# A change to a kernel

A Trainium2 kernel in raw Bass. Each change is traced through the code before it is run; then its result is given, and at the end why.

## The inputs

From the reference program:

~~~python
kernel_name = 'mk_gps_d2_gnn_r16_65ac3d'
~~~

The reference program's inputs, by name, type and shape:

~~~text
x: float32 [1250, 768]
src: int32 [21250]
dst: int32 [21250]
L0_gnn_W1: float32 [768, 768]
L0_gnn_a_src1: float32 [4, 192]
L0_gnn_a_dst1: float32 [4, 192]
L0_gnn_b1: float32 [768]
L0_gnn_W2: float32 [768, 768]
L0_gnn_a_src2: float32 [4, 192]
L0_gnn_a_dst2: float32 [4, 192]
L0_gnn_b2: float32 [768]
L0_mix_qkv_w: float32 [2304, 768]
L0_mix_qkv_b: float32 [2304]
L0_mix_proj_w: float32 [768, 768]
L0_mix_proj_b: float32 [768]
L0_mix_rf: float32 [256, 96]
L0_ffn_router_w: float32 [4, 768]
L0_ffn_router_b: float32 [4]
L0_ffn_w1: float32 [4, 768, 1536]
L0_ffn_b1: float32 [4, 1536]
L0_ffn_w2: float32 [4, 1536, 768]
L0_ffn_b2: float32 [4, 768]
L0_ffn_ln_g: float32 [768]
L0_ffn_ln_b: float32 [768]
L1_gnn_W1: float32 [768, 768]
L1_gnn_att_src1: float32 [768]
L1_gnn_att_dst1: float32 [768]
L1_gnn_b1: float32 [768]
L1_gnn_W2: float32 [768, 768]
L1_gnn_att_src2: float32 [768]
L1_gnn_att_dst2: float32 [768]
L1_gnn_b2: float32 [768]
L1_mix_Wq: float32 [768, 768]
L1_mix_bq: float32 [768]
L1_mix_Wk: float32 [768, 768]
L1_mix_bk: float32 [768]
L1_mix_Wv: float32 [768, 768]
L1_mix_bv: float32 [768]
L1_mix_Wo: float32 [768, 768]
L1_mix_bo: float32 [768]
L1_ffn_router_w: float32 [8, 768]
L1_ffn_w1: float32 [8, 128, 768]
L1_ffn_w2: float32 [8, 768, 128]
~~~

## The kernel

This version passes the check below. Parts that the changes do not touch are left out, as marked.

~~~python
import concourse.bass as bass
from concourse import mybir
from contextlib import ExitStack
F32 = mybir.dt.float32
BF16 = mybir.dt.bfloat16
U16 = mybir.dt.uint16
I32 = mybir.dt.int32
U32 = mybir.dt.uint32
ALU = mybir.AluOpType
ACT = mybir.ActivationFunctionType
AX = mybir.AxisListType.X
N, D = 1250, 768
T, NT = 125, 10
# ... lines 14 to 30 left out
H0, C0 = 4, 192
# ... lines 32 to 39 left out
def front(layer):
    if layer > 1:
        seq = [("h", (t, 0)) for t in range(NT)] + [("asrow", 0)]
        for t in range(NT):
            seq.append(("h", (t, 1)))
            seq += {3: [("rows", 0), ("step", 0)], 7: [("step", 1)]}.get(t, [])
        return seq
    if layer == 0:
# ... lines 48 to 65 stand in the diff
    def turned(stage, groups=range(3)):
        A.extend(("tr", stage, g, k) for g in groups for k in range(KD))
    def gat(layer):
        heads = H0 if layer < 2 else 1
        def rows(h):
            A.extend(("p", layer, h, i, q) for i in range(2) for q in range(3))
        for what, i in front(layer):
            if what == "h":
                A.append(("h", layer) + i)
            elif what in ("s", "turned_s"):
                A.append((what, i))
            elif what == "asrow":
                A.extend(("asrow", layer, i, q) for q in range(3))
            elif what == "rows":
                rows(i)
        if heads > 1:
            A.append(("pt", layer))
            V.extend(("acc", layer, h, b) for h in range(heads) for b in range(5))
        elif layer == 2:
            for g in range(5):
                V.extend((("acc", 2, g, 0), ("sum", g), ("acc", 2, g, 1), ("acc", 2, g, 2)))
        else:
            V.extend(("acc", layer, g, i) for g in range(5) for i in range(4))
    turned("ln0", range(5))
    keys = [("key", i) for i in range(NKEY)]
    def some_keys(n):
        for _ in range(n):
            V.append(keys.pop(0))
    for half in range(2):
        for t in range(NT):
            V.append(("v", t, half))
            some_keys(KEYS_BESIDE[half * NT + t])
    def qk(b):
        for i, x in enumerate("kq"):
            for c in range(3):
                V.append((x, b, c))
# ... lines 102 to 104 left out
    for h in range(MH):
        A.extend(("pk", h, i) for i in range(5))
        A.extend(("pq", h, m, c) for m in range(2) for c in range(3))
        V.append(("kv", h))
        if h in BLOCK_AFTER:
            qk(BLOCK_AFTER[h])
        V.extend(("num", h, i) for i in range(2))
# ... lines 112 to 128 stand in the diff
    for g in range(3):
        for k in range(KD):
            (A, V)[k % 2].append(("tr", "lnf", g, k))
    V.append(("logits",))
    for u in range(11):
        if u < 10:
            A.extend(("f1", u, i) for i in range(6))
        if u > 0:
            V.extend(("f2", u - 1, i) for i in range(4))
    turned("ln1", (0,))
    A.extend(("q1", m, 0) for m in range(KD))
    turned("ln1", (1, 2))
    A.extend(("q1", m, c) for c in (1, 2) for m in range(KD))
    V.extend(("k1", p, i) for p in range(5) for i in "bca")
    V.extend(("v1", t, half) for t in range(2) for half in range(2))
    V.extend(("v1", p, i) for p in range(1, 5) for i in "bca")
    V.extend(("kv1", i) for i in range(2))
    V.extend(("n1", t, i) for t in range(NT) for i in range(2))
    turned("mix1")
    V.extend(("proj1", t, half) for t in range(NT) for half in range(2))
# ... lines 149 to 151 left out
    A.extend(("g1", 0, i) for i in range(4))
    turned("lng", (2,))
    V.extend(("router", c) for c in range(3))
    V.append(("router_turned",))
    A.extend(("g1", 1, i) for i in range(4))
    V.append(("imp",))
    for c in range(6):
        if 1 < c < 5:
            A.extend(("g1", c, i) for i in range(4))
        if c == 0:
            V.append(("gates_turned",))
            V.extend(("gb", 0, i) for i in range(4))
        if c > 0:
            V.extend(("g2", c - 1, i) for i in (range(4) if c == 1 else "bca"))
    return V, A
def gps_kernel(nc, w, out):
    V_LIST, A_LIST = plan()
    V_AT = {name: i for i, name in enumerate(V_LIST)}
    A_AT = {name: i for i, name in enumerate(A_LIST)}
# ... lines 171 to 176 stand in the diff
    XMID0, X1, X2, XMID1, X3 = range(5)
    ctx = ExitStack()
    with ctx:
        def sem(name):
            return ctx.enter_context(nc.semaphore(name))
        ARENA = 53200
        arena = ctx.enter_context(nc.sbuf_tensor("arena", [128, ARENA], F32))
# ... lines 184 to 186 left out
        def mem(at, *shape):
            n = 1
            for s in shape:
                n *= s
            assert at + n <= ARENA, (at, shape)
            v = arena[:, at:at + n]
            if len(shape) == 1:
                return v
            names = "abcd"[:len(shape)]
            return v.rearrange(f"p ({' '.join(names)}) -> p {' '.join(names)}",
                               **{k: s for k, s in zip(names[1:], shape[1:])})
        XT_AT, B_AT, C_AT, D_AT = 0, 7500, 15260, 22940
        W_AT = D_AT + 6250
        F_AT = W_AT + KD * (D + 8)
        ROW_AT = ARENA - 6 * D
        K_AT = ROW_AT - 952
        XT = mem(XT_AT, KD, N)
# ... lines 204 to 209 left out
        ROW = [mem(ROW_AT + i * D, D) for i in range(6)]
        used = [K_AT]
        def small(*shape):
# ... lines 213 to 217 left out
            assert used[0] <= ROW_AT
            return mem(at, *shape) if shape else None
        IDENT = small(128)
# ... lines 221 to 227 left out
        ASC, ADC = SC2[:, 0], SC2[:, 1]
# ... lines 229 to 243 left out
        GATE = small(2)
        CO = small(16)
        IS = small(2, 4)
        B1C = small(2, HM)
        RW0 = small(KD, 4)
        RZ2 = small(2, 3, 2)
        BC = [small(KD) for _ in range(2)]
# ... lines 251 to 256 stand in the diff
        AT = mem(B_AT, KD, N)
        QK_AT = F_AT
        QKW = [mem(QK_AT + i * 1536, 2, KD, 128) for i in range(2)]
        QT, KT, SQ1, SQ2 = (mem(QK_AT + 3072 + i * N, N) for i in range(4))
        SQ3 = ROW[1][:, 0:500]
        PQ = mem(QK_AT + 8072, 2, N)
# ... lines 263 to 285 left out
        CS = [mem(F_AT + 4608, N), mem(F_AT + 4608 + N, N), mem(C_AT + 6250, N)]
        COUNTS = [arena[:, at:at + N].bitcast(U16).rearrange("p (a b) -> p a b", a=2)
                  for at in (F_AT + 7108, ROW_AT + N, ROW_AT + 2 * N)]
        SLOT_M = [mem(F_AT + 8358 + i * D, D) for i in range(2)]
        ZERO = in_d(N)
        QT3, KT3 = ZERO, in_d(N)
# ... lines 292 to 295 left out
        ET4 = [mem(F_AT + i * N, N) for i in range(4)]
        ET1 = [mem(F_AT + i * 2500, NT, 250) for i in range(2)]
        E2_AT = F_AT + 5000
        E24 = [mem(E2_AT + i * N, N) for i in range(2)]
        E21 = mem(E2_AT, NT, 250)
        SUMS = [arena[:, ROW_AT + (2 + i) * D:ROW_AT + (3 + i) * D].bitcast(BF16)[:, 0:N] for i in range(2)]
        PROW_0 = [[mem(F_AT + 7500, N), mem(B_AT + 6360, N)], [mem(B_AT + 3860 + i * N, N) for i in range(2)]]
        SCT = mem(F_AT, N)
        PROW_1 = [[mem(F_AT + 7500 + (2 * s + i) * N, N) for i in range(2)] for s in range(2)]
        PROWS = [PROW_0, PROW_1, PROW_1, PROW_1]
        ASROW_0 = [mem(C_AT + 6250, N), mem(ROW_AT, N)]
        ASROW_1 = [mem(F_AT + 12500, N), mem(F_AT + 3750, N)]
        ASROWS = [ASROW_0, ASROW_1, ASROW_1, ASROW_1]
        TURNED = [mem(C_AT + 6250, 2, 250), mem(C_AT + 6750, 2, 250), mem(F_AT + 11536, 2, 250)]
        WSUM = [ROW[3][:, i * 250:(i + 1) * 250] for i in range(2)]
# ... lines 311 to 331 left out
        QT1 = mem(D_AT, KD, N)
# ... lines 333 to 339 left out
        XS = [mem(D_AT + KD * N + i * 1500, 4, 3, T) for i in range(2)]
        assert D_AT + KD * N + 3000 <= F_AT
# ... lines 342 to 365 left out
        LGT = mem(B_AT, N)
        GATE_ROWS = mem(B_AT + N, T)
        GATE_B = [mem(at, 2, E1, T) for at in (B_AT + 1400, B_AT + 3400, B_AT + 5400, C_AT)]
        v_filled, a_filled = sem("v_filled"), sem("a_filled")
        v_drained, a_drained = sem("v_drained"), sem("a_drained")
# ... lines 371 to 385 left out
        mask_saved = sem("mask_saved")
        max_done = sem("maxima_made")
        b1_loaded, lt8_made = sem("b1_loaded"), sem("lt8_made")
        neg_loaded, ct_loaded = [sem(f"neg_loaded{i}") for i in range(5)], sem("ct_loaded")
        norm_row_made = sem("norm_row_made")
        wa_made, wa_kept = sem("score_weights_made"), sem("score_weights_kept")
        gw_loaded = [sem(f"gat_weight_loaded{i}") for i in range(4)]
# ... lines 393 to 398 stand in the diff
        et_made, et_used = sem("weights_made"), sem("weights_used")
        et_summed, xt_made = sem("weights_summed"), sem("next_input_made")
        y_loaded = [sem(f"tiles_loaded{i}") for i in range(5)]
        y_stored = [sem(f"tiles_stored{i}") for i in range(5)]
        pooled, routed, gate_exp = sem("pooled"), sem("experts_chosen"), sem("gate_exp")
        idx_made = sem("expert_index_made")
        rw_loaded = sem("router_loaded")
# ... lines 406 to 427 left out
        def _(pe):
            count = {"V": 0, "A": 0}
            def fill(ring, name):
                at, banks, drained = (V_AT, BANKS_V, v_drained) if ring == "V" else (A_AT, BANKS_A, a_drained)
                i = at[name]
                assert i == count[ring], (name, i, count[ring])
                count[ring] += 1
                if i >= len(banks):
                    pe.wait_ge(drained, i - len(banks) + 1)
                return banks[i % len(banks)]
            def ring_of(stage, k):
                return "V" if stage == "lnf" and k % 2 else "A"
            def mm(o, lhsT, rhs, start, stop, share=False):
                return pe.matmul(o, lhsT, rhs, start=start, stop=stop, skip_group_check=share)
            def turn(stage, source, ready, groups=range(3), table=TG):
                for g in groups:
                    t0, n = table[g]
                    for k in range(KD):
                        ready(t0 + n - 1)
                        ring = ring_of(stage, k)
                        b = fill(ring, ("tr", stage, g, k))
                        for i in range(n):
                            last = pe.transpose(b[:, i * T:(i + 1) * T], source[0:T, t0 + i, k * 128:(k + 1) * 128],
                                                IDENT[0:T, 0:T])
                        last.then_inc(v_filled if ring == "V" else a_filled, 1)
            def turned(stage, g=2):
                pe.wait_ge(a_drained, A_AT[("tr", stage, g, KD - 1)] + 1)
            def natural_product(ring, name, weight, n, xt, blocks=KD, n0=0, tile=0):
                b = fill(ring, name)
# ... lines 457 to 459 left out
                last.then_inc(v_filled if ring == "V" else a_filled, 1)
# ... lines 461 to 467 left out
            def key_rows():
                i = keys.pop(0)
                pe.wait_ge(keys_made, 1)
                b = fill("V", ("key", i))
                for j in range(min(KEYG, EC - i * KEYG)):
                    c = i * KEYG + j
                    last = pe.transpose(b[0:T, j * T:(j + 1) * T], KEY[0:T, c:c + 1].to_broadcast([T, T]),
                                        IDENT[0:T, 0:T])
# ... lines 476 to 485 left out
            def qk(blk):
                pe.wait_ge(qkw_loaded[blk % 2], 48 * (blk // 2 + 1))
                for i, x in ((1, "k"), (0, "q")):
                    for c, (n0, n) in enumerate(CH):
                        b = fill("V", (x, blk, c))
# ... lines 491 to 499 left out
            for h in range(MH):
# ... lines 501 to 503 left out
                for i in range(5):
                    b = fill("A", ("pk", h, i))
# ... lines 506 to 508 left out
                    last.then_inc(a_filled, 1)
                pe.wait_ge(folded, 6 * blk + 6)
                for m in range(2):
                    for c, (n0, n) in enumerate(CH):
                        b = fill("A", ("pq", h, m, c))
                        mm(b[:, 0:n], RFT[:, m * 128:(m + 1) * 128], qt[:, n0:n0 + n],
                           True, True).then_inc(a_filled, 1)
                pe.wait_ge(a_drained, A_AT[("pk", h, 4)] + 1)
                pe.wait_ge(v_ones, 1)
                pe.wait_ge(v_drained, V_AT[("v", NT - 1, 1)] + 1)
                b = fill("V", ("kv", h))
# ... lines 520 to 526 left out
                pe.wait_ge(a_drained, A_AT[("pq", h, 1, 2)] + 1)
                pe.wait_ge(v_drained, V_AT[("kv", h)] + 1)
                for i in range(2):
                    b = fill("V", ("num", h, i))
# ... lines 531 to 541 left out
            def mask(j):
                pe.wait_ge(count_summed, j + 1)
                for g, (t0, n) in enumerate(TG):
                    b = fill("V", ("mask", j, g))
                    for i in range(n):
                        last = pe.transpose(b[0:T, i * T:(i + 1) * T], CS[j % 3][0:T, (t0 + i) * T:(t0 + i + 1) * T],
                                            IDENT[0:T, 0:T])
                    last.then_inc(v_filled, 1)
            def column_rows(name, col):
                for q, (t0, n) in enumerate(TG):
                    b = fill("A", name + (q,))
                    for i in range(n):
                        last = pe.transpose(b[:, i * T:(i + 1) * T], col[0:T, t0 + i:t0 + i + 1].to_broadcast([T, 128]),
                                            IDENT[0:T, 0:T])
                    last.then_inc(a_filled, 1)
            pe.wait_ge(wa_made, 1)
            pe.wait_ge(h_ones, 1)
# ... lines 559 to 574 stand in the diff
                scores = 2 * heads
                beside = scores if layer != 1 else 0
                pe.wait_ge(wa_made, layer + 1)
                pe.wait_ge(h_ones, (2, 3, 4, 4)[layer])
                for what, i in front(layer):
                    if what == "asrow":
                        pe.wait_ge(as_made, layer + 1)
                        column_rows(("asrow", layer, i), ASC[:, i, :])
                    elif what == "h":
# ... lines 584 to 586 left out
                        natural_product("A", ("h", layer) + i, weight, HALF + beside * (1 - half), XT,
                                        n0=half * HALF + (scores if half else scores - beside), tile=t)
                    elif what == "s":
                        n0, n = CH[i]
                        b = fill("A", ("s", i))
                        for k in range(KD):
                            last = mm(b[0:2 * H0, 0:n], WS8[:, k, 0:2 * H0], XT[:, k, n0:n0 + n], k == 0, k == KD - 1)
                        last.then_inc(a_filled, 1)
                    elif what == "turned_s":
                        pe.wait_ge(a_drained, A_AT[("s", 2)] + 1)
                        b = fill("A", ("turned_s", 0))
                        for t in range(NT):
                            last = pe.transpose(b[0:T, t * 2 * H0:(t + 1) * 2 * H0], SCT[0:2 * H0, t * T:(t + 1) * T],
                                                IDENT[0:2 * H0, 0:2 * H0])
                        last.then_inc(a_filled, 1)
                    elif what == "rows":
                        rows(layer, i)
            def turned_columns(layer):
                pe.wait_ge(p_made, (layer + 1) * H0)
                b = fill("A", ("pt", layer))
                n = (H0 - 1) * NT
                for i, col in enumerate((P1C, P2C)):
                    last = pe.transpose(b[0:n, i * T:(i + 1) * T], col[0:T, 1:H0, :].rearrange("p a b -> p (a b)"),
                                        IDENT[0:T, 0:T])
                last.then_inc(a_filled, 1)
            def gat4(layer):
                gat_front(layer)
                turned_columns(layer)
                pe.wait_ge(a_drained, A_AT[("h", layer, NT - 1, 1)] + 1)
                for h in range(H0):
                    banks = [None] * 5
                    for j in range(NT):
                        n = (layer * H0 + h) * NT + j
                        pe.wait_ge(et_made, n + 1)
                        for t in range(NT):
                            if j == 0 and t % 2 == 0:
                                banks[t // 2] = fill("V", ("acc", layer, h, t // 2))
# ... lines 624 to 630 left out
            def rows(layer, h, parts=range(2)):
                pe.wait_ge(p_made, (0, H0, 2 * H0, 2 * H0 + 1)[layer] + h + 1)
                for i in parts:
                    column_rows(("p", layer, h, i), (P1C, P2C)[i][:, h, :])
            def gat1_turned():
                gat_front(2)
                pe.wait_ge(a_drained, A_AT[("h", 2, NT - 1, 1)] + 1)
                for g in range(5):
                    pe.wait_ge(et_made, 80 + g + 1)
                    for i in range(3):
                        b = fill("V", ("acc", 2, g, i))
# ... lines 642 to 647 left out
                        if i == 0:
                            pe.wait_ge(et_summed, g + 1)
                            b = fill("V", ("sum", g))
                            mm(b[:, 0:250], ONES[0:T, 0:1].to_broadcast([T, 128]), WSUM[g % 2][0:T],
                               True, True).then_inc(v_filled, 1)
            def gat1(layer):
                gat_front(layer)
                pe.wait_ge(a_drained, A_AT[("h", layer, NT - 1, 1)] + 1)
                for g in range(5):
                    pe.wait_ge(et_made, 80 + (layer - 2) * 5 + g + 1)
                    for tt in range(2):
                        for p in range(2):
                            b = fill("V", ("acc", layer, g, 2 * tt + p))
# ... lines 661 to 673 left out
            mm(b[:, 0:4], ONES[:, 0:1].to_broadcast([128, 128]), POOLC[:, 0:4], True, True).then_inc(v_filled, 1)
            for u in range(11):
                if u < 10:
                    e, c = divmod(u, 5)
                    for i in range(6):
# ... lines 679 to 688 left out
                        last.then_inc(a_filled, 1)
# ... lines 690 to 700 left out
            def q1(c):
                n0, n = CH[c]
                for m in range(KD):
# ... lines 704 to 706 left out
                    last.then_inc(a_filled, 1)
# ... lines 708 to 777 left out
            def up1(c, parts=range(4)):
                pe.wait_ge(gw1_loaded, 16)
                for i in parts:
# ... lines 781 to 786 left out
                    last.then_inc(a_filled, 1)
# ... lines 788 to 838 left out
            for c in range(6):
                if 1 < c < 5:
                    up1(c)
                if c == 0:
                    pe.wait_ge(gates_made, 1)
                    b = fill("V", ("gates_turned",))
                    pe.transpose(b[0:NT * E1, 0:T], GG[0:T].rearrange("p a b -> p (a b)"),
                                 IDENT[0:T, 0:T]).then_inc(v_filled, 1)
# ... lines 847 to 854 left out
                if c > 0:
# ... lines 856 to 863 left out
                    for i in range(4):
                        tt, half = divmod(i, 2)
                        b = fill("V", ("g2", c - 1, i))
# ... lines 867 to 870 left out
            assert count == {"V": len(V_LIST), "A": len(A_LIST)}
        @block.scalar
        def _(act):
            count = [0]
            own = [0]
            def bank(name):
                i = A_AT[name]
                assert i == count[0], (name, i, count[0])
                count[0] += 1
                return BANKS_A[i % ABANKS]
            def turn(stage, into, bias=None, groups=range(3), table=TG):
                for g in groups:
                    t0, n = table[g]
                    for k in range(KD):
                        act.wait_ge(a_filled, A_AT[("tr", stage, g, k)] + 1)
                        b = bank(("tr", stage, g, k))
                        o, i = into[:, k, t0 * T:(t0 + n) * T], b[:, 0:n * T]
                        if bias is None:
                            act.activation(o, i, ACT.Copy).then_inc(a_drained, 1)
                        else:
                            act.activation(o, i, ACT.Relu, bias=bias[:, k:k + 1]).then_inc(a_drained, 1)
# ... lines 892 to 928 left out
            for h in range(MH):
                for i in range(5):
                    act.wait_ge(a_filled, A_AT[("pk", h, i)] + 1)
                    b = bank(("pk", h, i))
                    act.activation(PK[0:T, 2 * i:2 * i + 2, :].rearrange("p a b -> p (a b)"), b[0:T, 0:2 * RF],
                                   ACT.Exp).then_inc(a_drained, 1)
                for m in range(2):
                    for c, (n0, n) in enumerate(CH):
                        act.wait_ge(a_filled, A_AT[("pq", h, m, c)] + 1)
                        b = bank(("pq", h, m, c))
                        act.activation(PQ[:, m, n0:n0 + n], b[:, 0:n], ACT.Exp).then_inc(a_drained, 1)
# ... lines 940 to 942 left out
            def rows(layer, h, parts=range(2)):
                for i in parts:
                    for q, (t0, n) in enumerate(TG):
                        act.wait_ge(a_filled, A_AT[("p", layer, h, i, q)] + 1)
                        b = bank(("p", layer, h, i, q))
                        act.activation(PROWS[layer][h % 2][i][:, t0 * T:(t0 + n) * T], b[:, 0:n * T],
                                       ACT.Copy).then_inc(a_drained, 1)
# ... lines 950 to 955 stand in the diff
                    act.wait_ge(prow_loaded[h % 2], 32 * (2 * layer + (h + 1) // 2) if h % 2 else 32 * (layer + 1))
                m = n - 4
                if m >= 0:
                    ml, mh, mj = m // (H0 * NT), m // NT % H0, m % NT
                    if mj < NT - 1:
                        act.wait_ge(et_used, (ml * H0 + mh) * (NT - 1) + mj + 1)
                    else:
                        act.wait_ge(v_filled, V_AT[("acc", ml, mh, 4)] + 1)
                act.activation(ET4[n % 4][0:T, :], PROWS[layer][h % 2][0][0:T, :], ACT.Exp, bias=ASC[0:T, h, j:j + 1])
# ... lines 965 to 973 left out
            def step1(layer, i):
                n = 80 + (layer - 2) * 5 + i
                act.wait_ge(a_drained, A_AT[("p", layer, 0, 1, 2)] + 1)
# ... lines 977 to 979 left out
                for j in range(NT):
                    act.activation(ET1[i % 2][0:T, j, :], PROW_1[0][0][0:T, cols], ACT.Exp, bias=ASC[0:T, 0, j:j + 1])
# ... lines 982 to 987 left out
            def h_tile(layer, t, half):
                act.wait_ge(a_filled, A_AT[("h", layer, t, half)] + 1)
                b = bank(("h", layer, t, half))
                if layer < 2:
                    o = hn_pair(layer, t, half)
                    v = b[0:T, 0:HALF]
                    if layer == 0 and half == 0:
                        act.activation(SC2[0:T, :, :, t], b[0:T, 0:2 * H0].rearrange("p (a h) -> p a h", a=2), ACT.Copy)
                        v = b[0:T, 2 * H0:HALF + 2 * H0]
                    v = v.rearrange("p (a b) -> p a b", a=2)
                else:
                    o = HN1[0:T, t, half * HALF:(half + 1) * HALF]
                    v = b[0:T, 0:HALF]
                    if half == 0:
                        act.activation(SC2[0:T, :, 0, t], b[0:T, 0:2], ACT.Copy)
# ... lines 1003 to 1010 stand in the diff
                    act.activation(ASROWS[layer][h % 2][:, t0 * T:(t0 + n) * T], b[:, 0:n * T],
                                   ACT.Copy).then_inc(a_drained, 1)
# ... lines 1013 to 1020 stand in the diff
                if layer in (0, 2):
                    for k in range(2):
                        act.wait_ge(slot_stored[k], (160, 0, 480)[layer])
                done = 0
                for what, i in front(layer):
                    if what == "h":
                        h_tile(layer, *i)
                    elif what == "s":
                        n0, n = CH[i]
                        act.wait_ge(a_filled, A_AT[("s", i)] + 1)
                        act.activation(SCT[0:2 * H0, n0:n0 + n], bank(("s", i))[0:2 * H0, 0:n], ACT.Copy).then_inc(a_drained, 1)
                    elif what == "turned_s":
                        act.wait_ge(a_filled, A_AT[("turned_s", 0)] + 1)
                        act.activation(SC2[0:T], bank(("turned_s", 0))[0:T, 0:2 * H0 * NT].rearrange(
                            "p (t a h) -> p a h t", t=NT, a=2), ACT.Copy).then_inc(a_drained, 1)
                    elif what == "asrow":
                        asrow(layer, i)
                    elif what == "rows":
                        rows(layer, i)
# ... lines 1040 to 1042 left out
                if layer < 2:
                    act.wait_ge(a_filled, A_AT[("pt", layer)] + 1)
                    b = bank(("pt", layer))
                    act.activation(PT[0:(H0 - 1) * NT].rearrange("p a b -> p (a b)"), b[0:(H0 - 1) * NT, 0:2 * T],
                                   ACT.Copy).then_inc(a_drained, 1)
# ... lines 1048 to 1059 left out
            def turn_lnf(g):
                t0, n = TG[g]
                for k in range(0, KD, 2):
                    act.wait_ge(a_filled, A_AT[("tr", "lnf", g, k)] + 1)
                    b = bank(("tr", "lnf", g, k))
                    act.activation(XT[:, k, t0 * T:(t0 + n) * T], b[:, 0:n * T], ACT.Copy,
                                   accum_out=POOL3[:, k, g:g + 1]).then_inc(a_drained, 1)
# ... lines 1067 to 1079 left out
            for u in range(10):
# ... lines 1081 to 1086 left out
                for i in range(6):
                    act.wait_ge(a_filled, A_AT[("f1", u, i)] + 1)
# ... lines 1089 to 1093 left out
                    last.then_inc(a_drained, 1)
# ... lines 1095 to 1110 left out
            act.activation(NBQ1, BQ1, ACT.Copy, scale=-1.0).then_inc(act_step, 1)
# ... lines 1112 to 1114 left out
            for c, (n0, n) in enumerate(CH):
                if c == 1:
                    turn("ln1", XT, groups=(1, 2))
                for m in range(KD):
                    if (c, m) == (0, 2):
                        pair_deviation(9)
                    act.wait_ge(a_filled, A_AT[("q1", m, c)] + 1)
# ... lines 1122 to 1127 left out
                    act.activation(TR[n_te % 2][:, 0:n], b[:, 0:n], ACT.Relu, bias=BQ1[:, m:m + 1]).then_inc(a_drained, 1)
# ... lines 1129 to 1155 left out
            def up1(c):
                for i in range(4):
                    act.wait_ge(a_filled, A_AT[("g1", c, i)] + 1)
                    b = bank(("g1", c, i))
                    act.activation(GA[c % 2][:, 2 * i:2 * i + 2, :], b[:, 0:500].rearrange("p (a b) -> p a b", a=2),
                                           ACT.Silu).then_inc(a_drained, 1)
# ... lines 1162 to 1169 left out
        def _(dve):
            count = [0]
            own = [0]
            def bank(name):
                i = V_AT[name]
                assert i == count[0], (name, i, count[0])
                count[0] += 1
                return BANKS_V[i % VBANKS]
# ... lines 1178 to 1237 left out
            dve.scalar_tensor_tensor(KEY[0:T], SRCF[0:T], float(N), DSTF[0:T], ALU.mult, ALU.add).then_inc(keys_made, 1)
# ... lines 1239 to 1242 left out
            def key_group():
# ... lines 1244 to 1246 left out
                for j in range(min(KEYG, EC - i * KEYG)):
                    c = i * KEYG + j
                    row = b[0:T, j * T:(j + 1) * T]
# ... lines 1250 to 1305 left out
            def score_weights(layer, blocks):
                heads = H0 if layer < 2 else 1
                a_s, a_d = (ROW[4], ROW[0], ROW[2], ROW[3], ROW[0], ROW[4], ROW[1], ROW[2])[2 * layer:2 * layer + 2]
# ... lines 1309 to 1314 left out
                for k in blocks:
                    for h in range(heads):
                        for i, row in enumerate((a_s, a_d)):
                            cols = slice(h * width, (h + 1) * width)
                            after(tok[i])
                            ins = dve.tensor_tensor_reduce(WA_PART[layer][i], weight[:, k, cols], row[:, cols], 1.0, 0.0,
# ... lines 1321 to 1327 left out
            now(dve.tensor_tensor(ROW[5][0:T], ROW[1][0:T], ROW[5][0:T], ALU.add))
# ... lines 1329 to 1331 left out
            for h in range(MH):
# ... lines 1333 to 1337 left out
                for i in range(2):
# ... lines 1339 to 1344 left out
                    dve.tensor_tensor(Y[0:T, 5 * i:5 * i + 5, h * MD:(h + 1) * MD], v[:, :, 0:MD],
                                              r.unsqueeze(2).to_broadcast([T, 5, MD]), ALU.mult).then_inc(v_drained, 1)
# ... lines 1347 to 1350 left out
                elif 3 < h < 7:
# ... lines 1352 to 1370 left out
            def count_sum(j):
# ... lines 1372 to 1375 left out
                dve.tensor_tensor(own_block, own_block, IDENT[0:T, 0:T], ALU.add).then_inc(count_summed, 1)
            def mask(t, half):
# ... lines 1378 to 1382 left out
                for g, (t0, n) in enumerate(TG):
                    dve.wait_ge(v_filled, V_AT[("mask", j, g)] + 1)
                    b = bank(("mask", j, g))
                    dve.tensor_scalar(NEG[0:T, t0:t0 + n, j * T:(j + 1) * T],
                                              b[0:T, 0:n * T].rearrange("p (a b) -> p a b", a=n),
                                              0.0, NEG_BIG, ALU.is_equal, ALU.mult).then_inc(v_drained, 1)
                if j + 1 < NT:
                    count_sum(j + 1)
            heads_done, maxima_done = [0], [0]
# ... lines 1392 to 1398 stand in the diff
                after(tok[n % 2])
                ins = dve.tensor_tensor_reduce(SUMS[n % 2][0:T] if layer < 2 else E24[n % 2][0:T, :], NEG[0:T, t, :],
                                               ASROWS[layer][h % 2][0:T, :], 1.0, -3e38, ALU.add, ALU.max, MX[0:T, h, t:t + 1])
                if t < NT - 1:
                    tok[n % 2] = step(ins)
                    return
                ins.then_inc(max_done, 1)
                heads_done[0] += 1
                dve.wait_ge(max_done, heads_done[0])
# ... lines 1408 to 1413 left out
            def source_scores(layer):
                hs = slice(0, H0 if layer < 2 else 1)
                dve.wait_ge(a_drained, A_AT[("turned_s", 0) if layer == 1 else ("h", layer, NT - 1, 0)] + 1)
                dve.tensor_scalar(AS2[0:T, hs], ASC[0:T, hs], SLOPE, None, ALU.mult).then_inc(as_made, 1)
# ... lines 1418 to 1425 left out
            for t in range(NT):
                project("proj", t, SLOT_M, ROW[5], mask)
                for _ in range(MAXIMA_AFTER.get(t, 0)):
                    maximum(0, *maxima.pop(0))
            assert not maxima
            def gat4(layer):
# ... lines 1432 to 1434 left out
                def drain_head(h):
                    for k in range(5):
# ... lines 1437 to 1442 left out
                        if layer == 0:
                            dve.tensor_tensor(Y[0:T, 2 * k:2 * k + 2, cols], v[:, :, 0:C0],
                                              r.unsqueeze(2).to_broadcast([T, 2, C0]), ALU.mult).then_inc(v_drained, 1)
# ... lines 1446 to 1489 left out
            def gat1(layer):
# ... lines 1491 to 1515 left out
                def drain_turned(g):
# ... lines 1517 to 1523 left out
                    for i in range(3):
                        dve.wait_ge(v_filled, V_AT[("acc", 2, g, i)] + 1)
                        b = b0 if i == 0 else bank(("acc", 2, g, i))
                        dve.tensor_tensor(TURNED[i], b[:, 0:500].rearrange("p (a b) -> p a b", a=2),
                                          WRCP.unsqueeze(1).to_broadcast([128, 2, 250]), ALU.mult).then_inc(v_drained, 1)
# ... lines 1529 to 1562 left out
            dve.wait_ge(a_drained, A_AT[("tr", "lnf", 2, KD - 2)] + 1)
# ... lines 1564 to 1568 left out
            dve.scalar_tensor_tensor(LG[:, :], b[:, 0:4], 1.0 / N, RB[:, :], ALU.mult, ALU.add).then_inc(v_drained, 1)
# ... lines 1570 to 1602 left out
            def clamp(u, i):
                dve.wait_ge(a_drained, A_AT[("f1", u, i)] + 1)
# ... lines 1605 to 1767 left out
            for c, (n0, n) in enumerate(CH):
# ... lines 1769 to 1773 left out
                if c == 1:
                    dve.wait_ge(m1w[1], 16)
                    dve.wait_ge(a_drained, A_AT[("tr", "ln1", 2, KD - 1)] + 1)
# ... lines 1777 to 1908 left out
            for c in range(6):
                if c == 0:
# ... lines 1911 to 1915 left out
                    for i in range(4):
                        dve.wait_ge(a_drained, A_AT[("g1", 0, i)] + 1)
# ... lines 1918 to 1921 left out
                elif c < 5:
                    dve.wait_ge(gate_rows_loaded[c - 1], 16)
                    for i in range(4):
                        dve.wait_ge(a_drained, A_AT[("g1", c, i)] + 1)
# ... lines 1926 to 2005 left out
        def _(sp):
            def load(o, i, s):
                sp.dma_start(o, i).then_inc(s, 16)
# ... lines 2009 to 2013 left out
            def vf(name):
                sp.wait_ge(v_filled, V_AT[name] + 1)
            def af(name):
                sp.wait_ge(a_filled, A_AT[name] + 1)
# ... lines 2018 to 2027 left out
            sp.wait_ge(zeros_made, 1)
# ... lines 2029 to 2031 left out
            load(RFT[0:MD], w["mix0_rf"], m0_small)
            load(QKB[0:MD], w["mix0_qkb"], m0_small)
            for r in range(3):
                load(QKB3[MD:128, r], w["mix0_qkb"][32 * r:32 * r + 32], m0_small)
            row_load(1, "mix0_bp", m0_small)
            def block_load(blk):
                g, r = divmod(blk, 3)
                for i in range(2):
                    load(QKW[blk % 2][:, i, :, 0:MD], w["mix0_qk"][4 * g + r][:, i], qkw_loaded[blk % 2])
                    if blk > 1:
                        sp.wait_ge(qkw_loaded[blk % 2], 48 * (blk // 2) + 16 * (i + 1))
                load(QKW[blk % 2][:, :, :, MD:128], w["mix0_qk"][4 * g + 3][:, :, :, 32 * r:32 * r + 32], qkw_loaded[blk % 2])
            def pieces_load(o, i, s):
                for k in range(KD):
                    for half in range(2):
                        n = slice(half * HALF, (half + 1) * HALF)
                        load(o[:, k, n], i[:, k, n], s)
                        sp.wait_ge(s, 16 * (2 * k + half + 1))
            block_load(0)
            block_load(1)
            load(RW0, w["ffn0_rw"], rw_loaded)
            load(RB, w["ffn0_rb"].to_broadcast([128, 4]), rw_loaded)
# ... lines 2054 to 2056 left out
            load(BC[0], w["gat0_bc"], bc_loaded)
# ... lines 2058 to 2060 left out
            sp.wait_ge(v_drained, V_AT[("v", NT - 1, 1)] + 1)
# ... lines 2062 to 2065 left out
            sp.wait_ge(wa_kept, 1)
# ... lines 2067 to 2076 left out
            def residual(n_pass, src, slots, dst, beside=lambda t: None, reused=lambda t: None,
                         behind=lambda t: None, begun=False):
                def get(t):
                    residual_get(n_pass, src, slots, t)
                if not begun:
                    get(0)
                    get(1)
                beside(0)
                beside(1)
                for t in range(NT):
                    n = n_pass * NT + t
                    sp.wait_ge(slot_done, n + 1)
                    o = dst[t * T:(t + 1) * T, :]
                    tile_load(o, slots[n % 2], slot_stored[n % 2])
                    stores[n % 2] += 32
                    behind(t)
                    if t + 2 < NT:
                        sp.wait_ge(slot_stored[n % 2], stores[n % 2])
                        reused(t)
                        get(t + 2)
                        beside(t + 2)
                for k in range(2):
                    sp.wait_ge(slot_stored[k], stores[k])
# ... lines 2100 to 2107 left out
            for t in range(2):
                residual_get(0, x, SLOT_M, t)
            for k in range(2):
                sp.wait_ge(added[k], 16 * (EC // 2))
            def count_load(j):
                if j >= 3:
                    sp.wait_ge(count_summed, j - 2)
                for k in range(2):
                    tile_load(COUNTS[j % 3][:, k, :], counts[k][j * T * N:(j + 1) * T * N, :].rearrange("(p n) o -> p (n o)", p=T),
# ... lines 2117 to 2126 stand in the diff
            sp.wait_ge(mask_saved, 64)
            af(("h", 0, NT - 1, 1))
            load(WS8[:, :, 2 * H0:], w["gat1_w"], gw_loaded[1])
            def target_rows(layer, between=lambda: None):
                sp.wait_ge(a_drained, A_AT[("pt", layer)] + 1)
                for i in range(2):
                    load(prow_dram[layer][i], PT[0:(H0 - 1) * NT, i, :], prow_saved)
                sp.wait_ge(prow_saved, 32 * (layer + 1))
                for h in range(1, H0):
                    if h == 2:
                        between()
                    if h > 1:
                        sp.wait_ge(slopes_made, (layer * H0 + h - 1) * NT)
                    for i in range(2):
                        row = prow_dram[layer][i, (h - 1) * NT:h * NT, :].rearrange("t q -> (t q)").rearrange("(o n) -> o n", o=1)
                        load(PROWS[layer][h % 2][i][0:T], row.to_broadcast([T, N]), prow_loaded[h % 2])
            def mask_load(stage, pieces=range(5)):
                for i in pieces:
                    if i % 2 == 0:
                        af(("tr", stage, i // 2, KD - 1))
                    tile_load(NEG[:, 2 * i:2 * i + 2, :].rearrange("p a b -> p (a b)"), neg_dram[:, 2 * i * N:(2 * i + 2) * N],
                              neg_loaded[i])
            target_rows(0)
            mask_load("gat0")
# ... lines 2151 to 2156 stand in the diff
                sp.wait_ge(v_drained, V_AT[("acc", 1, H0 - 1, i)] + 1)
                tiles_store(res[X1], i)
            sp.wait_ge(idx_made, 1)
            chosen = [sp.value_load(IDXI[0:1, 0:1], min_val=0, max_val=3)]
            for i, n0, n in ((0, 0, 128), (6, 128, 128), (1, 256, 256), (2, 512, 256), (3, 768, 256), (4, 1024, 256), (5, 1280, 256)):
                m = slice(n0, n0 + n)
                load(W1[:, :, m], w["ffn0_w1"][bass.DynSlice(chosen[0], 1)].rearrange(
                    "e p (k n) -> (e p) k n", k=KD)[:, :, m], f1_first[i])
                if i == 6:
                    chosen.append(sp.value_load(IDXI[0:1, 1:2], min_val=0, max_val=3))
                    for s in range(2):
                        load(B1C[:, s, :], w["ffn0_b1"][bass.DynSlice(chosen[s], 1)].rearrange("e p n -> (e p) n"), b1_loaded)
            for s in range(2):
                load(ROW[2 + s], w["ffn0_b2"][bass.DynSlice(chosen[s], 1), :].to_broadcast([128, D]), frow_loaded)
            for i in range(5):
                sp.wait_ge(y_stored[i], 32)
            load(W2.rearrange("p a b -> p (a b)"), w["ffn0_w2"][bass.DynSlice(chosen[0], 1)].rearrange("e p n -> (e p) n"), f2_loaded[0])
            af(("f1", 4, 5))
            load(W1.rearrange("p a b -> p (a b)"), w["ffn0_w1"][bass.DynSlice(chosen[1], 1)].rearrange("e p n -> (e p) n"), f1_loaded[1])
            vf(("f2", 4, 3))
            load(W2.rearrange("p a b -> p (a b)"), w["ffn0_w2"][bass.DynSlice(chosen[1], 1)].rearrange("e p n -> (e p) n"), f2_loaded[1])
# ... lines 2178 to 2180 left out
            def mixer_load(t):
                if t == 7:
                    sp.wait_ge(act_made, 10)
                    load(WQ, w["mix1_wq"], m1w[0])
                if t == 9:
                    vf(("f2", 9, 3))
                    load(WF[1], w["mix1_wk"], m1w[1])
                    load(BQ1, w["mix1_bq"], m1_small)
                    load(WF[0], w["mix1_wv"], m1w[2])
            residual(1, res[X1], SLOT_F, res[X2], mixer_load, lambda t: sp.wait_ge(pair_normed, t + 1))
            row_load(5, "gat3_b", grow_loaded[3])
            for t in range(2):
                residual_get(2, res[X2], SLOT_1, t)
            vf(("v1", 4, "a"))
            load(WF[1], w["mix1_wo"], m1w[3])
            vf(("n1", NT - 1, 1))
            tile_load(CT.rearrange("p a b -> p (a b)"), ct_dram, ct_loaded)
            load(WS[:, :, 2:], w["gat2_w"], gw_loaded[2])
            row_load(0, "gat2_as", grow_loaded[2])
            row_load(4, "gat2_ad", grow_loaded[2])
            load(BC[1], w["gat2_bc"], grow_loaded[2])
            residual(2, res[X2], SLOT_1, res[XMID1],
                     lambda t: mask_load("mix1", {0: (0, 1), 7: (2, 3), 9: (4,)}.get(t, ())), begun=True)
# ... lines 2204 to 2206 left out
            load(WS[:, :, 2:], w["gat3_w"], gw_loaded[3])
            sp.wait_ge(max_done, 2 * H0 + 2)
            tiles_load(res[XMID1])
            for i in range(5):
                if i == 3:
                    sp.wait_ge(et_made, 90)
                    load(GW1, w["ffn1_w1"], gw1_loaded)
                    load(RWT, w["ffn1_rw"], grw_loaded)
                sp.wait_ge(v_drained, V_AT[("acc", 3, i, 3)] + 1)
                tiles_store(res[X3], i)
            load(GW2, w["ffn1_w2"], gw2_loaded)
            for i in range(5):
                sp.wait_ge(y_stored[i], 64)
            def gate_rows(t):
                if t == 1:
                    sp.wait_ge(gate_rows_made, 1)
                    load(gates_dram, GATE_ROWS[0:NT * E1], gate_rows_saved)
                    sp.wait_ge(gate_rows_saved, 16)
                    for c in range(1, 5):
                        rows = gates_dram[2 * c * E1:2 * (c + 1) * E1, :].rearrange("a b -> (a b)").rearrange(
                            "(o n) -> o n", o=1)
                        load(GATE_B[c - 1].rearrange("p a b c -> p (a b c)"), rows.to_broadcast([128, 2 * E1 * T]),
                             gate_rows_loaded[c - 1])
            residual(3, res[X3], SLOT_2, out, gate_rows)
def _inputs(inputs):
# ... lines 2232 to 2236 left out
    def row(v):
# ... lines 2238 to 2260 left out
    for i, (layer, n) in enumerate(((0, 1), (0, 2), (1, 1), (1, 2))):
# ... lines 2262 to 2281 left out
~~~

## The check

Each version is built for the chip and then run in the instruction-level simulator with its race detector on. The run must end, and the outputs must be finite and agree with the reference within bounds. A version can fail by a data race, a semaphore race, a deadlock, NaN or inf, wrong values, a read of memory that it has not written, or a refusal by the build. The simulator fills memory that was never written with NaN and refuses most reads of bytes that still belong to an earlier tile. The race detector takes semaphore waits and drains, with what follows from them, as order. Queue order serves between TensorE's matmuls and transposes, except in the row-tile case below; on another engine it does not order a compute instruction's write after an earlier compute instruction's read, whatever the distance. It also counts as data races, when nothing orders them, two engines on one PSUM bank and 32-partition quadrant, reads included; two matmuls from different row tiles of one tiling mode into one bank and quadrant; and two Pool instructions in which different Q7 cores both read or both write the same 16 partitions, the cores being counted from each operand's start partition. A wait on an engine's compute instruction covers its earlier compute instructions. Most reads of SBUF or PSUM bytes last written under another tensor's name are refused, padding included.

## Change 1, to the kernel above

~~~diff
--- before.py
+++ after.py
@@ -48,18 +48,17 @@
         seq = []
         for t in range(NT):
             seq.append(("h", (t, 1)))
-            seq += {3: [("asrow", 3)], 4: [("rows", 0)], 5: [("step", 0)], 8: [("step", 1)]}.get(t, [])
+            seq += {4: [("rows", 0)], 5: [("step", 0)], 8: [("step", 1)]}.get(t, [])
         return seq
     seq = [("s", c) for c in range(3)]
     for t in range(NT):
         seq.append(("h", (t, 0)))
-        seq += {0: [("turned_s", 0)], 1: [("asrow", 0), ("asrow", 1)], 8: [("asrow", 2)]}.get(t, [])
+        seq += {0: [("turned_s", 0)]}.get(t, [])
     for t in range(NT):
         seq.append(("h", (t, 1)))
-        seq += {2: [("asrow", 3)], 4: [("rows", 0)], 5: [("step", 0)], 8: [("step", 1)]}.get(t, [])
+        seq += {4: [("rows", 0)], 5: [("step", 0)], 8: [("step", 1)]}.get(t, [])
     return seq
 COUNTS_BESIDE = {0: (3,), 1: (4,), 2: (5, 6), 3: (7, 8), 4: (9,)}
-ASROW_AFTER = {4: (0, 1), 8: (2,)}
 MAXIMA_AFTER = {5: 5, 6: 4, 7: 4, 8: 4, 9: 23}
 def plan():
     V, A = [], []
@@ -112,17 +111,14 @@
         some_keys(KEYS_AFTER_HEAD[h])
     assert not keys
     turned("mix0")
-    def asrow(h):
-        A.extend(("asrow", 0, h, q) for q in range(3))
     for t in range(NT):
         A.append(("h", 0, t, 0))
+    A.append(("ast",))
     for t in range(NT):
         for half in range(2):
             if 2 * t + half < NT:
                 V.extend(("mask", 2 * t + half, g) for g in range(3))
             V.append(("proj", t, half))
-        for h in ASROW_AFTER.get(t, ()):
-            asrow(h)
     gat(0)
     turned("gat0")
     gat(1)
@@ -171,6 +167,7 @@
     counts = [nc.dram_tensor(f"count_matrix{i}", [CNT, 1], U16).ap() for i in range(2)]
     ct_dram = nc.dram_tensor("ct_saved", [T, NT * N], U16).ap()
     neg_dram = nc.dram_tensor("neg_saved", [T, NT * N], BF16).ap()
+    as_dram = nc.dram_tensor("source_rows", [2, H0 * NT, T], F32).ap()
     prow_dram = [nc.dram_tensor(f"target_rows{i}", [2, (H0 - 1) * NT, T], F32).ap() for i in range(2)]
     gates_dram = nc.dram_tensor("gate_rows", [NT * E1, T], F32).ap()
     res = [nc.dram_tensor(f"residual{i}", [N, D], F32).ap() for i in range(5)]
@@ -251,6 +248,7 @@
         POOL3 = small(KD, 3)
         POOLW = small(KD, 3, 4)
         WA1S = small(KD, 2 * H0)
+        AST = ROW[2][:, 2 * T:3 * T]
         PT = ROW[2][:, 0:2 * T].rearrange("p (a b) -> p a b", a=2)
         STATS4 = ROW[5][:, 0:NT * H0 * 6].rearrange("p (a b c) -> p a b c", a=NT, b=H0)
         V0 = mem(B_AT, NT, MH, MD + 1)
@@ -393,6 +391,7 @@
         grow_loaded = [sem(f"gat_rows_loaded{i}") for i in range(4)]
         as_made, p_made, h_ones = sem("source_scores_made"), sem("target_scores_made"), sem("h_ones_made")
         gatb_loaded, bc_loaded = sem("gat1_bias_loaded"), sem("gat0_bias_loaded")
+        as_saved, asrow_loaded = sem("source_rows_saved"), [sem(f"source_rows_loaded{i}") for i in range(2)]
         prow_saved, prow_turned = sem("target_rows_saved"), sem("target_rows_turned")
         prow_loaded = [sem(f"target_rows_loaded{i}") for i in range(2)]
         slopes_made, larger_made = sem("slopes_made"), sem("larger_made")
@@ -559,16 +558,14 @@
             for t in range(NT):
                 natural_product("A", ("h", 0, t, 0), WS8, HALF + 2 * H0, XT, tile=t)
             pe.wait_ge(a_drained, A_AT[("h", 0, NT - 1, 0)] + 1)
+            b = fill("A", ("ast",))
+            pe.transpose(b[0:H0 * NT, 0:T], ASC[0:T].rearrange("p a b -> p (a b)"), IDENT[0:T, 0:T]).then_inc(a_filled, 1)
             pe.wait_ge(wp_loaded, 192)
             for t in range(NT):
                 for half in range(2):
                     if 2 * t + half < NT:
                         mask(2 * t + half)
                     natural_product("V", ("proj", t, half), WP, HALF, AT, n0=half * HALF, tile=t)
-                if t == 4:
-                    pe.wait_ge(v_drained, V_AT[("mask", NT - 1, 2)] + 1)
-                for h in ASROW_AFTER.get(t, ()):
-                    column_rows(("asrow", 0, h), ASC[:, h, :])
             def gat_front(layer):
                 heads = H0 if layer < 2 else 1
                 weight = (WS8, WS8, WS, WS)[layer]
@@ -950,6 +947,8 @@
             def step4(layer, i):
                 h, j = divmod(i, NT)
                 n = layer * H0 * NT + i
+                if (layer, i) == (1, 0):
+                    act.wait_ge(as_saved, 32)
                 if h == 0:
                     act.wait_ge(a_drained, A_AT[("p", layer, 0, 1, 2)] + 1)
                 elif j == 0:
@@ -1003,8 +1002,6 @@
                         v = b[0:T, 2:HALF + 2]
                 act.activation(o, v, ACT.Copy).then_inc(a_drained, 1)
             def asrow(layer, h):
-                if h > 1:
-                    act.wait_ge(max_done, layer * H0 + h - 1)
                 for q, (t0, n) in enumerate(TG):
                     act.wait_ge(a_filled, A_AT[("asrow", layer, h, q)] + 1)
                     b = bank(("asrow", layer, h, q))
@@ -1013,8 +1010,8 @@
             act.wait_ge(h_ones, 1)
             for t in range(NT):
                 h_tile(0, t, 0)
-            for h in range(H0 - 1):
-                asrow(0, h)
+            act.wait_ge(a_filled, A_AT[("ast",)] + 1)
+            act.activation(AST[0:H0 * NT], bank(("ast",))[0:H0 * NT, 0:T], ACT.Copy).then_inc(a_drained, 1)
             def gat(layer):
                 step = step4 if layer < 2 else step1
                 act.wait_ge(h_ones, (2, 3, 4, 4)[layer])
@@ -1392,7 +1389,9 @@
             def maximum(layer, h, t):
                 n = maxima_done[0]
                 maxima_done[0] += 1
-                if t == 0:
+                if t == 0 and layer < 2:
+                    dve.wait_ge(asrow_loaded[h % 2], 16 * (2 * layer + h // 2 + 1))
+                elif t == 0:
                     dve.wait_ge(a_drained, A_AT[("asrow", layer, h, 2)] + 1)
                 if 0 < layer < 3 and h == 0 and t % 2 == 0:
                     dve.wait_ge(neg_loaded[t // 2], 32 * layer)
@@ -2117,10 +2116,26 @@
                               count_loaded[j % 3])
             for j in range(3):
                 count_load(j)
-            def later_counts(t):
+            def source_row(layer, h):
+                if h > 1:
+                    sp.wait_ge(max_done, layer * H0 + h - 1)
+                row = as_dram[layer, h * NT:(h + 1) * NT, :].rearrange("t q -> (t q)").rearrange("(o n) -> o n", o=1)
+                load(ASROWS[layer][h % 2][0:T], row.to_broadcast([T, N]), asrow_loaded[h % 2])
+            def beside_projection(t):
                 for j in COUNTS_BESIDE.get(t, ()):
                     count_load(j)
-            residual(0, x, SLOT_M, res[XMID0], later_counts, begun=True)
+                if t == 0:
+                    sp.wait_ge(a_drained, A_AT[("ast",)] + 1)
+                    load(as_dram[0], AST[0:H0 * NT], as_saved)
+                if t == 6:
+                    sp.wait_ge(as_saved, 16)
+                    sp.wait_ge(v_drained, V_AT[("mask", NT - 1, 2)] + 1)
+                    source_row(0, 0)
+                    source_row(0, 1)
+                if t == 9:
+                    source_row(0, 2)
+            residual(0, x, SLOT_M, res[XMID0], beside_projection, begun=True)
+            source_row(0, 3)
             sp.wait_ge(v_drained, V_AT[("mask", NT - 1, 2)] + 1)
             tile_load(ct_dram, CT.rearrange("p a b -> p (a b)"), mask_saved)
             tile_load(neg_dram, NEG.rearrange("p a b -> p (a b)"), mask_saved)
@@ -2151,6 +2166,11 @@
             row_load(4, "ffn0_g", frow_loaded)
             sp.wait_ge(wa_made, 2)
             row_load(0, "ffn0_b", frow_loaded)
+            sp.wait_ge(a_drained, A_AT[("s", 2)] + 1)
+            load(as_dram[1].rearrange("(a t) q -> a (t q)", a=H0), SCT[0:H0], as_saved)
+            sp.wait_ge(as_saved, 32)
+            for h in range(H0):
+                source_row(1, h)
             sp.wait_ge(max_done, 2 * H0)
             target_rows(1, lambda: tiles_load(res[XMID0]))
             for i in range(5):
~~~

### Trace

1. The diff, hunk by hunk.
- `front`: the `asrow` entries of layers 0 and 1 go; `ASROW_AFTER` goes.
- `plan`: 12 A-ring entries of layer 0 become one `("ast",)` after the ten `("h", 0, t, 0)`.
- DRAM: `as_dram` [2, 40, 125] F32.
- SBUF: `AST = ROW[2][:, 2 * T:3 * T]`, columns 250 to 375 of ROW[2].
- Semaphores: `as_saved`, `asrow_loaded[0..1]`.
- PE: one transpose of `ASC` into an A bank; the per-head `column_rows` and a `v_drained` wait go.
- ACT: `step4` waits `as_saved` 32 at (1, 0); the `max_done` wait in `asrow` goes; a copy writes AST[0:40].
- DVE: `maximum` waits `asrow_loaded` for layers 0 and 1.
- SP: AST is stored in `beside_projection`, source rows are loaded by broadcast, and layer 1 stores SCT[0:4].

2. Ring counts. The planned A order is ten h tiles, then `ast`. PE fills `("ast",)` after waiting for h tile 9 to be drained; ACT takes `bank(("ast",))` after `h_tile(0, 9, 0)`. Layer 0's `front` has no `asrow` left in the printed tail, and layer 1 returns a list without it; layers 2 and 3 keep `("asrow", 0)`. All three readers use the same lists, so the rings agree.

3. The transpose. `ASC[0:T]` is [125, 4, 10], flattened to 40 columns; the output is b[0:40, 0:125] and the identity is 125 by 125. ACT reads PSUM and writes fp32 SBUF at partitions 0 to 39. ASC comes from `h_tile(0, t, 0)`, and PE waits `a_drained` for tile 9, which covers the earlier ones. This closes.

4. Semaphore values of `asrow_loaded`. Layer 0: h=0 needs 16 on sem 0, h=1 needs 16 on sem 1, h=2 and h=3 need 32. Layer 1: 48, 48, 64, 64. SP issues h=2 only after `max_done` 1, so after head 0's maxima, which waited for 16. No two loads on one semaphore are in flight with a waiter on the lower value, since layer 1's h=0 and h=1 come after layer 0's heads in SP order, with later waits between. `as_saved` is 16 after layer 0's store and SP waits 16 at t == 6; the second store brings 32. This closes.

5. Can SP and DVE block each other? `beside(6)` runs in loop trip t=4, after `slot_done` 5. It waits for mask 9, which belongs to projection tile 4, half 1, and `count_load(9)` was issued by `beside(4)` in trip 2. DVE's first maxima follow tile 5, whose slot was fetched before. `beside(9)` runs in trip 7 and waits `max_done` 1: maxima after tiles 5, 6 and 7 are 5+4+4 = 13, so head 0's ten finish without tile 9. `source_row(0, 3)` waits for 20 maxima; 23 more follow tile 9. There is no cycle in the printed lines.

6. Who else owns the bytes of AST? ROW[2] starts at ROW_AT + 2*768 = ROW_AT + 1536, so AST is ROW_AT + 1786 to ROW_AT + 1911. `COUNTS` is built over `arena[:, at:at + N]` with at = ROW_AT + N for slot 1: ROW_AT + 1250 to ROW_AT + 2500. AST lies wholly inside it. Slot 1's halves (a = 2, 1250 U16 each, 625 words) meet at ROW_AT + 1875, so AST covers the end of k = 0 and the start of k = 1. The loads place T = 125 partitions, so partitions 0 to 39 are included.

7. Is slot 1 live when AST is written? SP runs `for j in range(3): count_load(j)` before the residual pass, so count matrix 1 is loaded into slot 1. DVE reads it in `count_sum(1)`, called from `mask` with j = 0 after the bank of `("mask", 0, g)` is filled. PE fills that bank after it has issued the `ast` transpose. ACT writes AST after `a_filled` for `ast` alone; no wait on `count_summed` or `count_loaded` stands before that copy in the added lines. The copy and the `count_sum(1)` read therefore both follow the same transpose, and nothing orders one against the other. If ACT lands first, count 1 is corrupted; if DVE reads first, ACT still overwrites without a wait. The load of slot 1 itself is not waited for by ACT either.

8. The next reuse of slot 1. `beside(0)` issues `load(as_dram[0], AST[0:H0 * NT], as_saved)`, then `beside(1)` issues `count_load(4)`, which waits `count_summed` 2 and writes slot 1 again. The first wait on `as_saved` is at t == 6. The Trainium skill's DMA page says that two DMAs on the same queue are not ordered without a completion semaphore. So the store's read of AST and the load's write of the same words are a second conflict.

9. Later owners. SUMS[0] starts at ROW[2], but the maxima follow `asrow_loaded`, which SP reaches after `as_saved` 16. PT uses columns 0 to 250 only. ASROW_0[1] is ROW_AT to ROW_AT + 1250 and ends where slot 1 begins. ASROW_0[0] equals CS[2], and the wait on mask 9 precedes its load.

10. Layer 1. SCT rows 0 to 3 are the a = 0 heads by the `(t a h)` copy, and the rearranged DRAM view is [4, 1250], which matches. ET4[0] reuses SCT's bytes only after `as_saved` 32. The owners of F_AT + 12500 are partly left out, so nothing is claimed there.

11. Weighing. The certain fault is step 7: ACT's copy into AST against DVE's `count_sum(1)` on COUNTS[1], unordered on every schedule. Step 8 adds a DMA against a DMA. Wrong masks could follow from the same overlap, but with the detector on the overlap should be reported first as a data race.

Verdict before the run: it fails with a data race (chance of passing: 4 in 100).

### Result

The version failed with a data race.

~~~text
RaceCondition: Single-core race (core 0)
WRITE(arena) without proper synchronization with prior op WRITE(arena) that updates counts_loaded1 to 16, but this WRITE only waited on counts_loaded1 >= 0. The prior op is SDMA packets on HWDGE queue of SP (qSPDynamicHW) engines 0,1,2,3,4,5,6,7,8,9,10,11,12,13,14,15 (#93 on engine 0).
Prior Instruction I-14972 :  SP DMACopy out=[dt.uint16@arena_set+99684:[[106400, 112], [1, 1250]]] in=[dt.uint16@count_matrix0_set+156250:[[1250, 112], [1, 1250]]] queue=qSPDynamicHW mode=Copy oob_is_err=True cce_op=AluOpType.bypass single_packet=False ant_dge_precooked=True  update:S[counts_loaded1]+=16
Current Instruction I-7620 : ACT Activation wait:S[a_filled]>=147 out=[dt.float32@arena_set+50378:[[53200, 40], [1, 125]]] in=[dt.float32@psum_set+3584:[[4096, 40], [1, 125]], 0, 1, 0] func=ActivationFunctionType.Copy  update:S[a_drained]++1
~~~

## Trying a fix

Step 7 found it: I-7620 writes AST at word 50378 inside `COUNTS[1]`, whose `count_matrix0` load starts at uint16 99684, word 49842. ACT waits only `a_filled` 147, hence `counts_loaded1 >= 0`. Storage outside every count slot removes this and step 8's conflict without delaying either stream.

~~~diff
--- before.py
+++ after.py
@@ -249,5 +249,5 @@
         POOLW = small(KD, 3, 4)
         WA1S = small(KD, 2 * H0)
-        AST = ROW[2][:, 2 * T:3 * T]
+        AST = mem(B_AT + 7610, T)
         PT = ROW[2][:, 0:2 * T].rearrange("p (a b) -> p a b", a=2)
         STATS4 = ROW[5][:, 0:NT * H0 * 6].rearrange("p (a b c) -> p a b c", a=NT, b=H0)
~~~

The new words, B_AT + 7610 to 7735, lie past AT's 7500 and PROW_0's end at 7610, and before C_AT at B_AT + 7760. V0 likely covers them, but PE's `ast` transpose follows its last V0 matmuls, so `a_filled` orders ACT. No count load reaches them. No semaphore count or space total changes. The remaining risks are a left-out owner of this gap and a hidden ordering fault in the layer 1 broadcasts; both seem less likely than a pass. Chance of passing: 77 in 100.

The patched version passed the check.

The passing run confirms that the count load and ACT's copy no longer share words; the patched version was not run on a chip. The patch cures the fault by placement alone, adds no wait and keeps the whole change. Step 8's conflict goes too, though no run showed it. That `V0` covers the new words is inferred, since the lines that set `MH` and `MD` are left out. That no other view over this gap is in use at the time rests on the passing run, as part of the layout is not printed.

## Why change 1 failed

The deciding rule is that a write into memory a DMA is filling must be ordered after that DMA's full completion. The Trainium skill's page "DMA: Bandwidth & Descriptors" states that only the full increment of 16 means that all the data has landed.

Before the change no AST existed. ACT copied layer 0's score rows straight into `ASROW_0`, whose second view ends where slot 1 begins and whose first lies at C_AT + 6250, and PE filled their banks only after its wait for mask 9. A chip could be harmed, since matrix or source scores would be overwritten depending on timing (not run).

The trace in hindsight. The forecast of a data race was right. Step 6 decided it, by finding AST inside slot 1 of `COUNTS`. Step 7 named the reported pair only in its closing sentence, "The load of slot 1 itself is not waited for by ACT either"; step 11 ranked the read by `count_sum(1)` first, whereas the checker met the load's write. That read rests on left-out lines, since the operands of `count_sum` are not printed. The second fault, in step 8 (AST's store against `count_load(4)`), is not in the patched version, because AST no longer lies in slot 1; no run shows it. The reason given in step 8 is broader than the rule: within one ring a later packet's write does come after an earlier packet's read, and the conflict is real because the two DMAs spread the rows they share differently over the engines (40 partitions against 112), so that shared bytes ride different engines, across which nothing is ordered. Steps 2 to 5 hold, and the patched version, which keeps those lines, supports their finding no deadlock.

To carry over. When a change places a new buffer in an arena by an old buffer's name, list every view over those addresses, including those built from raw offsets such as `ROW_AT + N`, and check that each access through the new name is ordered against the conflicting accesses through the others, loads in flight and later loads included.
